# A change to a kernel

A Trainium2 kernel in raw Bass. Each change is traced through the code before it is run; then its result is given, and at the end why.

## The inputs

From the reference program:

~~~python
kernel_name = 'mk_adaln_d1_jaxref_r8_2cc42c'
~~~

The reference program's inputs, by name, type and shape:

~~~text
L0_attn_x: float32 [4, 512, 128]
L0_attn_Wq: float32 [128, 128]
L0_attn_bq: float32 [128]
L0_attn_Wk: float32 [128, 128]
L0_attn_bk: float32 [128]
L0_attn_Wv: float32 [128, 128]
L0_attn_bv: float32 [128]
L0_attn_Wo: float32 [128, 128]
L0_attn_bo: float32 [128]
L0_ffn_Wm: float32 [128, 128]
L0_ffn_bm: float32 [128]
L0_ffn_expert_emb: float32 [16, 16]
L0_ffn_W1: float32 [16, 16, 64]
L0_ffn_b1: float32 [16, 64]
L0_ffn_W2: float32 [16, 64, 16]
L0_ffn_b2: float32 [16, 16]
L0_ffn_Wo: float32 [128, 128]
L0_ffn_bo: float32 [128]
L0_c: float32 [4, 128]
L0_wmod: float32 [128, 768]
~~~

## The kernel

This version passes the check below. Parts that the changes do not touch are left out, as marked.

~~~python
from contextlib import ExitStack
import numpy as np
import concourse.bass as bass
from concourse import mybir
ALU = mybir.AluOpType
ACT = mybir.ActivationFunctionType
AX = mybir.AxisListType
BF16 = mybir.dt.bfloat16
F32 = mybir.dt.float32
P = 128
NB, T, D = 4, 512, 128
TT = T // P
NH, HS = 16, 8
NR = HS // 2
NP = NH // 2
BLK = 64
NS = T // BLK
NG = 2
GP = NP // NG
VW = P // GP
FH, FD, NE, FI = 8, 16, 16, 64
NEP = NE // 2
HR = 32
EPS = 1e-5
SCALE = float(np.float32(1.0) / np.sqrt(np.float32(HS)))
MASKED = -1e30
TAKEN = -3e38
BF16_ONES = float(np.array([0x3F803F80], np.uint32).view(np.float32)[0])
PARTS_L = (0, 0, 0, 1, 1, 2)
PARTS_R = (0, 1, 2, 0, 1, 0)
NC = len(PARTS_L)
SHIFT = 6
TROWS = NC * FD + 3
def columns(*widths):
    out, at = {}, 0
    for name, w in widths:
        out[name] = (at, at + w)
        at += w
    return out, at
A_COLS, A_W = columns(("we", P), ("wd", P), ("wv", D), ("cos", T), ("sin", T), ("be", 1), ("bd", 1),
                      ("cT", NB), ("wmod", 6 * D), ("bv", D))
B_COLS, B_W = columns(("woT", D), ("bout", D), ("wm", D), ("bm", 1), ("emb", D), ("w2", NEP * HR),
                      ("b2", 2), ("wof", 2 * D), ("bof", D), ("sum", HR), ("first", NE), ("keep", 2))
LN_LINKS, ROPE_LINKS, SHIFT_LINKS, NORM_LINKS, SPLIT_LINKS, ROUTE_LINKS = 7, 4, 4, 2, 3, 14
MAX_UNITS = [(s, k, n) for s in reversed(range(NS))
             for n in [min(GP, T // (BLK * (s + 1)))] for k in range(0, GP, n)]
SCORE_UNITS = [(s, 2 * k, 2, 1) for s in range(4) for k in range(2)] + [
    (4, 0, GP, 2), (5, 0, GP, 2), (6, 0, GP, GP), (7, 0, GP, GP)]
NU = len(SCORE_UNITS)
TURN_AT, ROUTE_AT = 16, 20
EARLY = 4
STEPS = [(hp, half) for hp in range(FH // 2) for half in range(2)]
EH = NEP // 2
UNITS = NG * NU + len(STEPS) * EH
RING = 8
CONSUMED = NG * NS + 2 * len(STEPS)
GMS = 2 * FH
HALVES = 2 * len(STEPS)
MAXIMA = [[("max", g, u) for u in range(len(MAX_UNITS))] for g in range(NG)]
MAXIMA = MAXIMA[0] + MAXIMA[1][:6] + [("mT", 0)] + MAXIMA[1][6:] + [("mT", 1)]
CHUNKS = {}
# ... lines 62 to 65 left out
PREPARE = ["xT", "ue", "uo"]
MISC = {"first": PREPARE + ["v0", "v1"] + MAXIMA,
# ... lines 68 to 72 left out
MISC_N = len(MISC["loop"])
MISC_START = {"first": 0, "second": len(MISC["first"]), "loop": len(MISC["first"]) + len(MISC["second"])}
# ... lines 75 to 77 left out
SOFT, EXPERT = NG * NU, len(STEPS) * EH
CONSUMER = {"softmax": [u // NU * NS + SCORE_UNITS[u % NU][0] for u in range(SOFT)],
            "experts": [2 * (u // EH) + 1 for u in range(EXPERT)]}
GROUPS = {"softmax": NG * NS, "experts": 2 * len(STEPS)}
assert SOFT % RING == 0 and EXPERT % RING == 0
def softmax_at(m, turn=None):
    if turn is None and m == 0:
        return 0, 0, None
    b = m - 1 if turn is None else turn
    return UNITS * b + SOFT, CONSUMED * b + GROUPS["softmax"], "experts"
def experts_at(b, last=False):
    if last:
        return UNITS * b + SOFT, CONSUMED * b + GROUPS["softmax"], "experts"
    return UNITS * b + 2 * SOFT, CONSUMED * b + 2 * GROUPS["softmax"], "softmax"
def weighted(n):
    hp, half = STEPS[n // 2]
    return 2 * hp + n % 2, half
Q_BLOCKS = [[(c, 0) for c in range(4)], [(c, 0) for c in range(4, NC)] + [(c, 1) for c in range(NC)]]
STACKED = {"k_dense": 16 * NC, "q_block0": 16 * len(Q_BLOCKS[0]), "q_block1": 16 * len(Q_BLOCKS[1]), "q_dense": 16 * NC, "k_block": 32 * NC}
CREDIT = {
    "misc_read": 2, "ring_read": 2, "nm_ready": NG,
    "k_dense_stacked": STACKED["k_dense"], "q_block0_stacked": 0, "q_block1_stacked": STACKED["q_block1"], "q_dense_stacked": STACKED["q_dense"],
    "k_block_stacked": 0, "shift_stacked0": 96,
    "shift_stacked1": 96, "t_stacked": 16 * NC, "gm_ready0": GMS // 2, "gm_ready1": GMS // 2, "biased": GMS // 2, "stored": 16,
}
def build(nc, x, pack_a, pack_b, w1_rows, shift_ones, out):
    with ExitStack() as ctx:
        def sb(name, shape, dt=F32):
            return ctx.enter_context(nc.sbuf_tensor(name, shape, dt))
        big = ctx.enter_context(nc.psum_tensor("big", [P, 4, T], F32))
        misc = ctx.enter_context(nc.psum_tensor("misc", [P, 2, T], F32))
        acc = ctx.enter_context(nc.psum_tensor("acc", [P, 2, T], F32))
        ca = sb("ca", [P, A_W])
        cb = sb("cb", [P, B_W])
        A = {k: ca[:, a:b] for k, (a, b) in A_COLS.items()}
        B = {k: cb[:, a:b] for k, (a, b) in B_COLS.items()}
        w2 = B["w2"].rearrange("p (e c) -> p e c", e=NEP)
        wof = B["wof"].rearrange("p (k c) -> p k c", k=2)
        xs = sb("xs", [P, NB, TT, D])
        ident = sb("ident", [P, P])
        tabled = sb("tabled", [P, 1])
        marked = sb("marked", [P, 1])
        minus_half = sb("minus_half", [P, TT])
        identb = sb("identb", [P, P], BF16)
        later_key = sb("later_key", [P, BLK], BF16)
        earlier_query = sb("earlier_query", [P, BLK], BF16)
        sil = sb("sil", [P, 3, NB])
        mod = sb("mod", [P, 6, NB])
        modb = sb("modb", [P, 2, 6])
        gate = sb("gate", [P, 2, NB, D])
        wog = sb("wog", [P, D])
        bog = sb("bog", [P, D])
        wofg = sb("wofg", [P, 2, D])
        bofg = sb("bofg", [P, D])
        stats = sb("stats", [P, 2, TT, 6])
        mean = sb("mean", [P, 2, TT])
# ... lines 134 to 141 left out
        qk = [sb(f"qk{j}", [P, T], BF16) for j in range(3)]
        q_dense = sb("q_dense", [P, NP, T], BF16)
        k_dense = sb("k_dense", [P, NP, T], BF16)
        qk_turned = [sb(f"qk_turned{j}", [P, BLK, NS], BF16) for j in range(3)]
        q_block = sb("q_block", [P, NP, 2, BLK * NS], BF16)
        k_block = sb("k_block", [P, NP, 2, BLK * NS], BF16)
        vals = sb("vals", [P, NP, NS, VW])
        mx = sb("mx", [P, NG, GP, NS])
        nm = sb("nm", [GP * NS, NG, 3, P], BF16)
        nmr = sb("nmr", [GP * NS, P])
        ring = sb("ring", [P, RING, 2 * T])
        osb = sb("osb", [P, T])
# ... lines 154 to 172 left out
        combT = sb("combT", [P, 2, T])
        sums = [osb, yT]
        biased = [osb[:, :], yT[:, :]]
        hT2 = rot
        osum = lg[:, :, :].rearrange("p (t h) e -> p t (h e)", t=TT)
        gsign = gm[:, 0, :].rearrange("p (b d) -> p b d", b=NB)
        gabs = [gm[:, 1 + k, :].rearrange("p (b d) -> p b d", b=NB) for k in range(2)]
        silb = gm[:, 3, :].rearrange("p (b d) -> p b d", b=NB)
        w1f = gm[:, 4:6, :].rearrange("p a t -> p (a t)")
        w1p = gm[:, 6, :].bitcast(BF16)
        s = {n: ctx.enter_context(nc.semaphore(n)) for n in (
            "a_loaded", "b_loaded", "x0_loaded", "x_loaded", "w1_loaded", "ones_loaded",
            "zeroed", "cleared", "marks", "tabled", "shapes_ready", "exp_ready", "abs_ready", "sil_ready", "mod_ready",
            "gates_filled", "setup_link", "modb_ready", "w1_ready",
            "var_ready", "pow_ready", "xn_ready", "out_gates", "expert_gates", "xb_ready", "x1b_ready",
            "misc_filled", "misc_read", "ring_filled", "ring_read", "consumed", "acc_read",
            "qk_ready", "qk_turned", "k_dense_stacked", "q_block0_stacked", "q_block1_stacked", "q_dense_stacked", "k_block_stacked", "nm_ready",
            "shift_stacked0", "shift_stacked1", "tp_ready", "t_stacked", "ex_ready", "w_ready",
            "gm_ready0", "gm_ready1", "biased", "stored", "ln_link", "rope_link", "shift_link", "norm_link", "split_link",
            "route_link")}
        w_spread = [ctx.enter_context(nc.semaphore(f"w_spread{k}")) for k in range(GMS)]
        shift_stacked = [s["shift_stacked0"], s["shift_stacked1"]]
        def use_of(here, name):
            return MISC_START[here[0]] + MISC[here[0]].index(name)
        def bank(here, name):
            return misc[:, use_of(here, name) % 2, :]
        def wait_bank_free(eng, here, name):
            eng.wait_ge(s["misc_read"], here[1] * MISC_N + use_of(here, name) + 1)
        def wait_filled(eng, here, name):
            eng.wait_ge(s["misc_filled"], here[1] * MISC_N + use_of(here, name) + 1)
        def wait_read(eng, here, name):
            eng.wait_ge(s["misc_read"], here[1] * MISC_N + use_of(here, name) + 1 + CREDIT["misc_read"])
        def wait_stacked(eng, stack, b):
            name = f"{stack}_stacked"
            if isinstance(b, int) and b * STACKED[stack] + CREDIT[name] == 0:
                return
            eng.wait_ge(s[name], b * STACKED[stack] + CREDIT[name])
        def wait_consumed(eng, phase, c):
            eng.wait_ge(s["consumed"], phase[1] + c + 1)
        def wait_slot_free(eng, kind, phase, u):
            if u >= RING:
                wait_consumed(eng, phase, CONSUMER[kind][u - RING])
            elif phase[2]:
                wait_consumed(eng, phase, CONSUMER[phase[2]][u - RING] - GROUPS[phase[2]])
        def wait_softmax_over(eng, m, turn=None):
            if turn is not None:
                wait_consumed(eng, softmax_at(None, turn), GROUPS["softmax"] - 1)
            elif m:
                wait_consumed(eng, softmax_at(m - 1), GROUPS["softmax"] - 1)
        def block_diagonal(eng, dst, c, a, j, at, stack):
            r = SHIFT + 2 * NR * c + NR * a
            turned = qk_turned[j][at + 32 * a:at + 32 * a + 32, :, :].rearrange("r q s -> r (q s)")
            eng.dma_start(dst[r:r + NR, :, a, :], turned).then_inc(s[f"{stack}_stacked"], 16)
        def wait_weighted(eng, b, n):
            eng.wait_ge(s[f"gm_ready{n % 2}"], b * (GMS // 2) + n // 2 + 1 + GMS // 2)
        def wait_taken(eng, b, n):
            if n % 2:
                eng.wait_ge(s["biased"], b * (GMS // 2) + n // 2 + 1 + GMS // 2)
            else:
                wait_weighted(eng, b, n)
        block = ctx.enter_context(nc.Block())
        @block.sync
        def _(sp):
# ... lines 236 to 242 left out
            for n in ("k_dense_stacked", "q_block1_stacked", "q_dense_stacked", "shift_stacked0", "shift_stacked1", "t_stacked", "stored"):
                sp.sem_inc(s[n], CREDIT[n])
            sp.wait_ge(s["zeroed"], 1)
            sp.dma_start(k_block[0:SHIFT].rearrange("r p a t -> r (p a t)").bitcast(F32), shift_ones).then_inc(s["ones_loaded"], 16)
            def wait_part(link, per, before, b, j):
                if j < 2:
                    sp.wait_ge(s[link], b * per + before + 2 * j + 1)
                else:
                    sp.wait_ge(s["qk_ready" if link == "rope_link" else "tp_ready"], b + 1)
            def dense(dst, parts, at, done, b=None):
                last = -1
                for c, j in sorted(enumerate(parts), key=lambda x: x[1]):
                    if b is not None and j != last:
                        wait_part("rope_link", ROPE_LINKS, 1, b, j)
                        last = j
                    r = SHIFT + 2 * NR * c
                    sp.dma_start(dst[r:r + 2 * NR, :, :], qk[j][at:at + 64, :]).then_inc(s[done], 16)
            def stack_k(b):
                dense(k_dense, PARTS_R, 64, "k_dense_stacked", b)
            def stack_q_block(b):
                sp.wait_ge(s["qk_turned"], 3 * b + 3)
                for c, a in Q_BLOCKS[1]:
                    block_diagonal(sp, q_block, c, a, PARTS_L[c], 0, "q_block1")
            def stack_q(b, turn=None):
                wait_softmax_over(sp, b, turn)
                dense(q_dense, PARTS_L, 0, "q_dense_stacked")
            def stack_shift(b):
                for g in range(NG):
                    sp.wait_ge(s["nm_ready"], b * NG + g + 1 + CREDIT["nm_ready"])
                    for a in range(2):
                        for j in range(3):
                            r = 3 * a + j
                            sp.dma_start(q_dense[r:r + 1, GP * g:GP * g + GP, :],
                                         nm[:, g, j, BLK * a:BLK * a + BLK]).then_inc(shift_stacked[g], 16)
            def stack_tokens(b):
                last = -1
                for c, j in enumerate(PARTS_L):
                    if j != last:
                        wait_part("split_link", SPLIT_LINKS, 0, b, j)
                        last = j
                    sp.dma_start(tstack[FD * c:FD * c + FD, :, :], tp[j][:, :]).then_inc(s["t_stacked"], 16)
            def spread_weights(here):
                wait_read(sp, here, "wT")
                for n in range(GMS):
                    h, half = weighted(n)
                    r = 32 * (h // 2) + 2 * (h % 2) + half
                    src = wT[r:r + 29:4, :].unsqueeze(1).to_broadcast([NE // 2, FD, T])
                    sp.dma_start(gm[:, n, :], src).then_inc(w_spread[n], 16)
            def store(here):
                wait_read(sp, here, "fo")
                ov = out.rearrange("b (t p) d -> b p t d", p=P)
                sp.dma_start(ov[here[1]], osum).then_inc(s["stored"], 16)
            sp.wait_ge(s["cleared"], 2)
            stack_k(0)
            sp.wait_ge(s["zeroed"], 2)
            stack_q_block(0)
            stack_q(0)
# ... lines 300 to 308 left out
                stack_q_block(b + 2)
                spread_weights(here)
                stack_q(b + 2, b)
                stack_shift(b + 2)
                store(here)
            for here in (("late", NB - 2), ("last", NB - 1)):
                stack_tokens(here[1])
                spread_weights(here)
                store(here)
            sp.wait_ge(s["stored"], 16 * NB + CREDIT["stored"])
        @block.gpsimd
        def _(pool):
            for t in (later_key, earlier_query, ident, identb):
                pool.memset(t[:, :], 0.0)
            pool.memset(minus_half[:, :], -0.5).then_inc(s["shapes_ready"], 1)
            pool.wait_ge(s["shapes_ready"], 1)
            for t in (ident, identb):
                pool.affine_select(out=t[:, :], in_=t[:, :], compare_op=ALU.not_equal, fill=1.0, base=0,
                                   pattern=[[-1, P]], channel_multiplier=1).then_inc(s["shapes_ready"], 1)
            for h in range(2):
                rows = slice(BLK * h, BLK * h + BLK)
                pool.wait_ge(s["shapes_ready"], 3 + 2 * h)
                pool.affine_select(out=later_key[rows], in_=later_key[rows], compare_op=ALU.is_ge, fill=MASKED,
                                   base=0, pattern=[[-1, BLK]], channel_multiplier=1).then_inc(s["shapes_ready"], 1)
                pool.affine_select(out=earlier_query[rows], in_=earlier_query[rows], compare_op=ALU.is_ge,
                                   fill=MASKED, base=0, pattern=[[1, BLK]],
                                   channel_multiplier=-1).then_inc(s["shapes_ready"], 1)
            pool.wait_ge(s["shapes_ready"], 7)
            pool.memset(k_block[:].rearrange("r p a t -> r (p a t)").bitcast(F32), 0.0).then_inc(s["zeroed"], 1)
            pool.memset(q_block[:].rearrange("r p a t -> r (p a t)").bitcast(F32), 0.0).then_inc(s["zeroed"], 1)
            pool.wait_ge(s["zeroed"], 2)
            def mark():
                pool.tensor_tensor(marked[:, 0:1], minus_half[:, 0:1], minus_half[:, 1:2], ALU.add)\
                    .then_inc(s["marks"], 1)
            def stack_q(b):
                if not isinstance(b, int):
                    pool.wait_ge(s["marks"], 2 * b)
                pool.wait_ge(s["qk_turned"], 3 * b + 3)
                mark()
                for c, a in Q_BLOCKS[0]:
                    block_diagonal(pool, q_block, c, a, PARTS_L[c], 0, "q_block0")
            K_BLOCKS = [(c, a, j) for c, j in enumerate(PARTS_R) for a in range(2)]
            def stack_k(b, turn=None):
                pool.wait_ge(s["marks"], 2 * b + 1)
                wait_softmax_over(pool, b, turn)
                mark()
            def k_blocks(blocks):
                for c, a, j in blocks:
                    block_diagonal(pool, k_block, c, a, j, 64, "k_block")
            def rsqrt(n, norm):
                pool.wait_ge(s["var_ready"], n + 1)
                pool.tensor_tensor(rpow[:, norm, :], var[:, norm, :], minus_half[:, :], ALU.pow).then_inc(s["pow_ready"], 1)
            def fold_out(b, here=None):
                if here:
                    wait_read(pool, here, "ao")
                ready = s["out_gates"]
                pool.tensor_tensor(wog[:, :], B["woT"], gate[:, 0, b, :], ALU.mult).then_inc(ready, 1)
                pool.tensor_tensor(bog[:, :], B["bout"], gate[:, 0, b, :], ALU.mult).then_inc(ready, 1)
                pool.wait_ge(ready, 2 * b + 2)
                pool.tensor_tensor(xb[:, :, :], xs[:, b, :, :],
                                   bog[:, :].unsqueeze(1).to_broadcast([P, TT, D]), ALU.add).then_inc(s["xb_ready"], 1)
            def fold_experts(here):
                b = here[1]
                pool.wait_ge(s["misc_read"], b * MISC_N + MISC_START[here[0]] + CREDIT["misc_read"])
                ready = s["expert_gates"]
                pool.tensor_tensor(bofg[:, :], B["bof"], gate[:, 1, b, :], ALU.mult).then_inc(ready, 1)
                for k in range(2):
                    pool.tensor_tensor(wofg[:, k, :], wof[:, k, :], gate[:, 1, b, :], ALU.mult).then_inc(ready, 1)
            def add_bias(here):
                b = here[1]
                wait_read(pool, here, "ao")
                pool.wait_ge(s["expert_gates"], 3 * b + 1)
                pool.tensor_tensor(x1b[:, :, :], x1[:, :, :],
                                   bofg[:, :].unsqueeze(1).to_broadcast([P, TT, D]), ALU.add).then_inc(s["x1b_ready"], 1)
            def experts_out(b, blocks=()):
                blocks = list(blocks)
                for n in range(1, GMS, 2):
                    pool.wait_ge(w_spread[n], 16 * b + 32)
                    pool.wait_ge(s["gm_ready1"], b * (GMS // 2) + n // 2 + GMS // 2)
                    wait_taken(pool, b, n)
                    pool.tensor_tensor(gm[:, n, :], biased[n // 2 % 2], gm[:, n, :], ALU.mult).then_inc(s["gm_ready1"], 1)
                    k_blocks(blocks[:2])
                    del blocks[:2]
# ... lines 392 to 419 left out
            fold_out(NB - 1, here)
            add_bias(here)
            experts_out(NB - 2)
            here = ("last", NB - 1)
            fold_experts(here)
            rsqrt(2 * NB - 1, 1)
            add_bias(here)
            experts_out(NB - 1)
        @block.scalar
        def _(act):
            act.sem_inc(s["ring_read"], CREDIT["ring_read"])
            act.sem_inc(s["biased"], CREDIT["biased"])
            act.wait_ge(s["a_loaded"], 16)
            act.activation(sil[:, 0, :], A["cT"], ACT.Exp, scale=-1.0).then_inc(s["exp_ready"], 1)
            act.wait_ge(s["gates_filled"], 1)
            for k in range(2):
                act.activation(gabs[k], big[:, 1 + k, :].rearrange("p (b d) -> p b d", b=NB), ACT.Abs)\
                   .then_inc(s["abs_ready"], 1)
            def transform(kind, phase, u, src, dst, func, scale):
                act.wait_ge(s["ring_filled"], phase[0] + u + 1)
                wait_slot_free(act, kind, phase, u)
                act.activation(dst, src, func, scale=scale).then_inc(s["ring_read"], 1)
            def turn(b):
                for stack in ("q_block0", "q_block1", "k_block"):
                    wait_stacked(act, stack, b)
                act.wait_ge(s["qk_ready"], b + 1)
                for j in range(3):
                    act.copy(qk_turned[j][:, :, :],
                             qk[j][:, :].rearrange("r (s q) -> r q s", q=BLK)).then_inc(s["qk_turned"], 1)
            def softmax(phase, between):
                for u in range(SOFT):
                    if u in between:
                        between[u]()
                    blk, _, n, per = SCORE_UNITS[u % NU]
                    w = per * (T - BLK * blk)
                    src = big[:, 2 * (u % 2):2 * (u % 2) + n // per, 0:w]
                    dst = ring[:, u % RING, 0:w * (n // per)].rearrange("p (k w) -> p k w", w=w)
                    transform("softmax", phase, u, src, dst, ACT.Exp, SCALE)
            def take_sums(phase):
                for g in range(NG):
                    wait_consumed(act, phase, NS * g + NS - 1)
                    act.copy(sums[g][:, :], acc[:, g, :]).then_inc(s["acc_read"], 1)
            def route(here):
                wait_read(act, here, "lg")
                act.activation(ex[:, :, :], lg[:, :, :], ACT.Exp).then_inc(s["ex_ready"], 1)
            def load_table(func):
                act.activation(tabled[:, 0:1], minus_half[:, 0:1], func).then_inc(s["tabled"], 1)
            def add_bias(b, phase, n):
                _, half = weighted(n)
                wait_consumed(act, phase, n)
                wait_weighted(act, b, n - 4)
                act.activation(biased[n // 2 % 2], acc[:, 1, :], ACT.Identity,
                               bias=B["b2"][:, half:half + 1]).then_inc(s["biased"], 1)
            def experts(b, phase):
                act.wait_ge(s["tabled"], 2 * b + 1)
                load_table(ACT.Gelu)
                for u in range(EXPERT):
                    src = big[:, 2 * (u % 2):2 * (u % 2) + 2, :]
                    dst = ring[:, u % RING, :].rearrange("p (k w) -> p k w", k=2)
                    transform("experts", phase, u, src, dst, ACT.Gelu, 1.0)
                    n = u // 2 - 2
                    if u % 2 and n > 0 and n % 2:
                        add_bias(b, phase, n)
                add_bias(b, phase, GMS - 1)
                act.wait_ge(s["tabled"], 2 * b + 2)
                load_table(ACT.Exp)
            act.wait_ge(s["shapes_ready"], 1)
            load_table(ACT.Exp)
            turn(0)
            softmax(softmax_at(0), {TURN_AT: lambda: turn(1)})
            take_sums(softmax_at(0))
            for b in range(NB - 2):
                softmax(softmax_at(None, b), {TURN_AT: lambda: turn(b + 2), ROUTE_AT: lambda: route(("loop", b))})
                take_sums(softmax_at(None, b))
                experts(b, experts_at(b))
            softmax(softmax_at(NB - 1), {ROUTE_AT: lambda: route(("late", NB - 2))})
            take_sums(softmax_at(NB - 1))
            experts(NB - 2, experts_at(NB - 2))
            route(("last", NB - 1))
            experts(NB - 1, experts_at(NB - 1, last=True))
        @block.vector
        def _(dve):
            for n in ("misc_read", "nm_ready", "gm_ready0"):
                dve.sem_inc(s[n], CREDIT[n])
            def links(name, per, b, part=0, parts=1):
                done = [part * (per // parts)]
                def link(ins):
                    done[0] += 1
                    assert done[0] <= (part + 1) * (per // parts)
                    ins.then_inc(s[name], 1)
                    dve.wait_ge(s[name], b * per + done[0])
                return link
            link = links("setup_link", 100, 0)
            for t in (k_dense, q_dense):
                dve.memset(t[:].rearrange("r p t -> r (p t)").bitcast(F32), 0.0).then_inc(s["cleared"], 1)
            link(dve.memset(vals[:].rearrange("q p s w -> q (p s w)"), 0.0))
            dve.wait_ge(s["exp_ready"], 1)
            link(dve.tensor_scalar(sil[:, 1, :], sil[:, 0, :], 1.0, None, ALU.add))
            link(dve.reciprocal(sil[:, 0, :], sil[:, 1, :]))
            link(dve.tensor_tensor(sil[:, 2, :], sil[:, 0, :], A["cT"], ALU.mult))
            dve.tensor_copy(silb, sil[:, 2, :].unsqueeze(2).to_broadcast([P, NB, P])).then_inc(s["sil_ready"], 1)
            dve.wait_ge(s["mod_ready"], 1)
            link(dve.tensor_copy(mod[:].rearrange("p k b -> p (k b)"), big[:, 0, 0:6 * NB]))
            for k in (1, 4):
                link(dve.tensor_scalar(mod[:, k, :], mod[:, k, :], 1.0, None, ALU.add))
            for a in range(2):
                link(dve.memset(vals[BLK * a:BLK * a + BLK, :, :, (HS + 1) * a + HS:(HS + 1) * a + HS + 1], 1.0))
            def fold_gates():
                dve.wait_ge(s["abs_ready"], 2)
                for k in range(2):
                    raw = big[:, 1 + k, :].rearrange("p (b d) -> p b d", b=NB)
                    link(dve.tensor_scalar(gsign, raw, 0.0, 2.0, ALU.is_ge, ALU.mult))
                    link(dve.tensor_scalar(gabs[k], gabs[k], 0.25, None, ALU.max))
                    link(dve.scalar_tensor_tensor(out=gate[:, k, :, :].rearrange("p b d -> p (b d)"),
                                                  in0=gm[:, 0, :], scalar=-1.0, in1=gm[:, 1 + k, :],
                                                  op0=ALU.add, op1=ALU.mult))
                dve.sem_inc(s["gates_filled"], 1)
            def cut_weights():
                link(dve.memset(tstack[96:P].rearrange("r h t -> r (h t)").bitcast(F32),
                                BF16_ONES))
                dve.wait_ge(s["b_loaded"], 16)
                dve.wait_ge(s["w1_loaded"], 16)
                less1, less2 = B["keep"][:, 0:1], B["keep"][:, 1:2]
                link(dve.tensor_copy(w1p, w1f))
                link(dve.scalar_tensor_tensor(out=w1f, in0=w1p, scalar=less1, in1=w1f, op0=ALU.mult, op1=ALU.add))
                link(dve.tensor_copy(w1p, w1f))
                link(dve.scalar_tensor_tensor(out=w1s[:, :], in0=w1p, scalar=less2, in1=w1f, op0=ALU.mult, op1=ALU.add))
                dve.sem_inc(s["w1_ready"], 1)
# ... lines 548 to 562 left out
            def normalise(src, n, norm, link):
# ... lines 564 to 573 left out
                ins.then_inc(s["xn_ready"], 1)
            def modulate(norm, dst, here, unit, n):
                scale, shift = modb[:, norm, 3 * norm + 1:3 * norm + 2], modb[:, norm, 3 * norm:3 * norm + 1]
                dve.wait_ge(s["modb_ready"], n + 1)
                wait_filled(dve, here, unit)
                dve.tensor_scalar(dst[:, :], bank(here, unit), scale, shift, ALU.mult, ALU.add).then_inc(s["misc_read"], 1)
            def cut(src, parts, link, done):
                link(dve.tensor_copy(parts[0][:, :], src))
                link(dve.tensor_tensor(rest[:, :], src, parts[0][:, :], ALU.subtract))
                link(dve.tensor_copy(parts[1][:, :], rest[:, :]))
                dve.tensor_tensor(parts[2][:, :], rest[:, :], parts[1][:, :], ALU.subtract).then_inc(s[done], 1)
            def rotate(here, b):
# ... lines 586 to 596 left out
                cut(rot[:, :], qk, link, "qk_ready")
            def values(here, b, turn=None):
                wait_softmax_over(dve, b, turn)
                for k in range(2):
                    unit = f"v{k}"
                    wait_filled(dve, here, unit)
                    src = bank(here, unit).rearrange("q (s p a d) -> q s p a d", s=4, p=NP, a=2)
                    bv = A["bv"].rearrange("q (p a d) -> q p a d", p=NP, a=2)
                    for a in range(2):
                        h = slice(BLK * a, BLK * a + BLK)
                        dst = vals[h, :, 4 * k:4 * k + 4, (HS + 1) * a:(HS + 1) * a + HS]
                        ins = dve.tensor_tensor(
                            dst.rearrange("q p s d -> q s p d"), src[h, :, :, a, :],
                            bv[h, :, a, :].unsqueeze(1).to_broadcast([BLK, 4, NP, HS]), ALU.add)
                    ins.then_inc(s["misc_read"], 1)
            def maximum(here, g, u):
                blk, k, n = MAX_UNITS[u]
                w = BLK * (blk + 1)
                unit = ("max", g, u)
                wait_filled(dve, here, unit)
                src = bank(here, unit)[:, 0:n * w].rearrange("p (n w) -> p n w", w=w)
                dve.tensor_reduce(mx[:, g, k:k + n, blk], src, AX.X, ALU.max).then_inc(s["misc_read"], 1)
            def maxima(here, b, uses):
                for use in uses:
                    if use[0] == "max":
                        maximum(here, *use[1:])
                    else:
                        shift(here, b, use[1])
# ... lines 625 to 636 left out
            def divide(here, m, g):
                link = links("norm_link", NORM_LINKS, m, g, NG)
                unit = ("oT", g)
                wait_filled(dve, here, unit)
                rows = bank(here, unit).rearrange("p (k c) -> p k c", c=VW)[:, :, 0:2 * (HS + 1)]
                rows = rows.rearrange("p k (a d) -> p k a d", a=2)
                link(dve.reciprocal(rden[:, g], rows[:, :, :, HS]))
                dve.tensor_tensor(y[:, :, g], rows[:, :, :, 0:HS].rearrange("p (t k) a d -> p t k a d", k=GP),
                                  rden[:, g].rearrange("p (t k) a -> p t k a", k=GP).unsqueeze(4)
                                  .to_broadcast([P, TT, GP, 2, HS]),
                                  ALU.mult).then_inc(s["misc_read"], 1)
            def turn_output(here):
                wait_filled(dve, here, "yT")
                dve.tensor_copy(yT[:, :], bank(here, "yT")).then_inc(s["misc_read"], 1)
            def residual(here):
                dve.wait_ge(s["xb_ready"], here[1] + 1)
                wait_filled(dve, here, "ao")
                dve.tensor_tensor(x1[:].rearrange("p t d -> p (t d)"), bank(here, "ao"),
                                  xb[:].rearrange("p t d -> p (t d)"), ALU.add).then_inc(s["misc_read"], 1)
                wait_read(dve, here, "ao")
            def tokens(here):
                b = here[1]
                link = links("split_link", SPLIT_LINKS, b)
                wait_filled(dve, here, "tT")
                dve.tensor_scalar(tf[:, :], bank(here, "tT"), B["bm"], None, ALU.add).then_inc(s["misc_read"], 1)
                wait_read(dve, here, "tT")
                dve.wait_ge(s["t_stacked"], 16 * NC * b + CREDIT["t_stacked"])
                cut(tf[:, :], tp, link, "tp_ready")
# ... lines 665 to 668 left out
                def wide(t):
                    return t[:, :].unsqueeze(2).to_broadcast([P, n, NE])
# ... lines 671 to 699 left out
            def take_weights(here):
                wait_filled(dve, here, "wT")
                for k in range(GMS):
                    dve.wait_ge(w_spread[k], 16 * here[1] + 16)
                dve.tensor_copy(wT[:, :], bank(here, "wT")).then_inc(s["misc_read"], 1)
            def comb(here, k):
                wait_filled(dve, here, f"cb{k}")
                dve.tensor_copy(combT[:, k, :], bank(here, f"cb{k}")).then_inc(s["misc_read"], 1)
            def experts_out(here, phase, ahead=False):
                b = here[1]
                for n in range(GMS):
# ... lines 711 to 791 left out
            experts_out(here, experts_at(NB - 1, last=True))
        @block.tensor
        def _(pe):
            def matmul(dst, lhsT, rhs, start=True, stop=True):
                return pe.matmul(dst, lhsT, rhs, start=start, stop=stop)
            pe.wait_ge(s["a_loaded"], 16)
            pe.wait_ge(s["sil_ready"], 1)
            for k in range(6):
                ins = matmul(big[:, 0, NB * k:NB * k + NB], A["wmod"][:, D * k:D * k + D], sil[:, 2, :])
            ins.then_inc(s["mod_ready"], 1)
            for k, at in enumerate((2, 5)):
                for b in range(NB):
                    ins = matmul(big[:, 1 + k, D * b:D * b + D], silb[:, b, :], A["wmod"][:, D * at:D * at + D])
            ins.then_inc(s["gates_filled"], 1)
            pe.wait_ge(s["shapes_ready"], 7)
            def filled(ins):
                ins.then_inc(s["misc_filled"], 1)
            def transposed(here, unit, tiles):
                wait_bank_free(pe, here, unit)
                for t, src in enumerate(tiles):
                    ins = pe.transpose(bank(here, unit)[0:P, P * t:P * t + P], src, ident[:, :])
                filled(ins)
            def norm1(here, n):
                pe.wait_ge(s["xn_ready"], n + 1)
                transposed(here, "xT", [xn[:, t, :] for t in range(TT)])
            def project(here):
                wait_read(pe, here, "xT")
                for unit, w in (("ue", "we"), ("uo", "wd")):
                    wait_bank_free(pe, here, unit)
                    filled(matmul(bank(here, unit), A[w], hT[:, :]))
            def values(here):
                for k in range(2):
                    unit = f"v{k}"
                    wait_bank_free(pe, here, unit)
                    for j in range(4):
                        at = BLK * (4 * k + j)
                        for a in range(2):
                            ins = matmul(bank(here, unit)[BLK * a:BLK * a + BLK, D * j:D * j + D], hT[:, at:at + BLK], A["wv"])
                    filled(ins)
            def blocks(stack, p, blk):
                return stack[:, p, :, :].rearrange("r a t -> r (a t)")[:, blk:2 * T:NS]
            def maxima(here, uses):
                for use in uses:
                    wait_bank_free(pe, here, use)
                    dst = bank(here, use)
                    g = use[1]
                    if use[0] == "mT":
                        wait_read(pe, here, ("max", g, len(MAX_UNITS) - 1))
                        filled(pe.transpose(dst[0:GP * NS, 0:P], mx[:, g].rearrange("p k s -> p (k s)"), ident[:, :]))
                        continue
                    blk, k, n = MAX_UNITS[use[2]]
                    w, at = BLK * (blk + 1), BLK * blk
                    for j in range(n):
                        p = GP * g + k + j
                        matmul(dst[:, w * j:w * j + w], blocks(q_block, p, blk), k_dense[:, p, 0:w], stop=False)
                        ins = matmul(dst[:, w * j + at:w * j + w], identb[:, :], later_key[:, :], start=False)
                    filled(ins)
            def scores(phase, u):
                g = u // NU
                blk, k0, n, per = SCORE_UNITS[u % NU]
                w, at = T - BLK * blk, BLK * blk
                pe.wait_ge(s["ring_read"], phase[0] + u + 1)
                for j in range(n):
                    p = GP * g + k0 + j
                    bk, col = 2 * (u % 2) + j // per, (j % per) * w
                    matmul(big[:, bk, col:col + w], blocks(k_block, p, blk), q_dense[:, p, at:T], stop=False)
                    ins = matmul(big[:, bk, col:col + BLK], identb[:, :], earlier_query[:, :], start=False)
                ins.then_inc(s["ring_filled"], 1)
            def weigh(m, phase, g, blk):
                units = [u for u in range(NU) if SCORE_UNITS[u][0] == blk]
                pe.wait_ge(s["ring_read"], phase[0] + g * NU + units[-1] + 1 + CREDIT["ring_read"])
                w = T - BLK * blk
                if blk == 0 and phase[2]:
                    pe.wait_ge(s["acc_read"], NG * m)
                    wait_taken(pe, m - 1, g - 2)
                for k in range(GP):
                    u = next(x for x in units if SCORE_UNITS[x][1] <= k < SCORE_UNITS[x][1] + SCORE_UNITS[x][2])
                    at = (k - SCORE_UNITS[u][1]) * w
                    ins = matmul(acc[VW * k:VW * k + VW, g, BLK * blk:T], vals[:, GP * g + k, blk, :],
                                 ring[:, (g * NU + u) % RING, at:at + w], start=(blk == 0), stop=(blk == NS - 1))
                ins.then_inc(s["consumed"], 1)
            def sums_out(here, m, g):
                pe.wait_ge(s["acc_read"], NG * m + g + 1)
                transposed(here, ("oT", g), [sums[g][:, P * t:P * t + P] for t in range(TT)])
            def early_scores(m, phase, k):
                if k == 0:
                    wait_stacked(pe, "q_dense", m + 1)
                    wait_stacked(pe, "k_block", m + 1)
                    pe.wait_ge(shift_stacked[0], 96 * (m + 1) + CREDIT["shift_stacked0"])
                for u in range(EARLY // 2 * k, EARLY // 2 * (k + 1)):
                    scores(phase, u)
            def softmax(m, phase, between):
                late = []
                for g in range(NG):
                    if g:
                        pe.wait_ge(shift_stacked[g], 96 * (m + 1) + CREDIT["shift_stacked0"])
                    for blk in range(NS):
                        for u in range(NU):
                            if SCORE_UNITS[u][0] == blk and (g or u >= EARLY):
                                scores(phase, g * NU + u)
                        if late:
                            weigh(m, phase, *late.pop())
                        late.append((g, blk))
                        if (g, blk) in between:
                            between[g, blk]()
                weigh(m, phase, *late.pop())
            def turn_output(here):
                transposed(here, "yT", [y[:, t].rearrange("p g k a d -> p (g k a d)") for t in range(TT)])
            def project_out(here):
                wait_bank_free(pe, here, "ao")
                wait_read(pe, here, "yT")
                pe.wait_ge(s["out_gates"], 2 * here[1] + 2)
                for t in range(TT):
                    ins = matmul(bank(here, "ao")[:, D * t:D * t + D], yT[:, P * t:P * t + P], wog[:, :])
                filled(ins)
            def turn_residual(here, n):
                pe.wait_ge(s["xn_ready"], n + 1)
                transposed(here, "x1T", [xn[:, t, :] for t in range(TT)])
            def tokens(here):
                wait_bank_free(pe, here, "tT")
                wait_read(pe, here, "x1T")
                filled(matmul(bank(here, "tT"), B["wm"], hT2[:, :]))
            def logits(here):
                wait_bank_free(pe, here, "lg")
                wait_read(pe, here, "tT")
                for t in range(TT):
                    ins = matmul(bank(here, "lg")[:, P * t:P * t + P], tf[:, P * t:P * t + P], B["emb"])
                filled(ins)
            def routed(here):
                pe.wait_ge(s["w_ready"], here[1] + 1)
                transposed(here, "wT", [second[:, FH * t:FH * t + FH, :].rearrange("p h e -> p (h e)") for t in range(TT)])
            def hidden(phase, step, e):
                hp, half = STEPS[step]
                u = EH * step + e
                pe.wait_ge(s["ring_read"], phase[0] + u + 1)
                at = 2 * FI * (EH * half + e)
                for k in range(2):
                    ins = matmul(big[:, 2 * (u % 2) + k, :], w1s[:, at:at + 2 * FI], tstack[:, 2 * hp + k, :])
                ins.then_inc(s["ring_filled"], 1)
            def outputs(b, phase, sums_read, step, k):
                hp, half = STEPS[step]
                u0 = EH * step
                n = 2 * step + k
                pe.wait_ge(s["ring_read"], phase[0] + u0 + EH + CREDIT["ring_read"])
                pe.wait_ge(s["acc_read"], sums_read)
                wait_taken(pe, b, n - 2)
                for e in range(EH):
                    ins = matmul(acc[HR * e:HR * e + HR, n % 2, :], w2[:, EH * half + e, :],
                                 ring[:, (u0 + e) % RING, T * k:T * k + T])
                ins.then_inc(s["consumed"], 1)
            def combine(here, k):
# ... lines 943 to 951 left out
                filled(ins)
            def experts(here, phase, sums_read, ahead=False, next_sums=None):
                b = here[1]
                pe.wait_ge(s["t_stacked"], 16 * NC * (b + 1) + CREDIT["t_stacked"])
                for t in range(HALVES + 2):
# ... lines 957 to 966 left out
                    maxima(here, units[2:])
                    if t == 0 and next_sums is not None:
                        sums_out(here, next_sums, 0)
                    if t == 2:
                        routed(here)
                        if next_sums is not None:
                            sums_out(here, next_sums, 1)
                        if ahead:
                            values(here)
                            wait_stacked(pe, "k_dense", b + 3)
                            wait_stacked(pe, "q_block0", b + 3)
                            wait_stacked(pe, "q_block1", b + 3)
# ... lines 979 to 981 left out
                if ahead:
                    maxima(here, CHUNKS[HALVES + 1])
                    early_scores(b + 2, softmax_at(None, b + 1), 0)
                combine(here, 1)
                if ahead:
                    early_scores(b + 2, softmax_at(None, b + 1), 1)
                wait_bank_free(pe, here, "fo")
                pe.wait_ge(s["expert_gates"], 3 * b + 3)
                wait_read(pe, here, "cb1")
                for t in range(TT):
                    for k in range(2):
                        ins = matmul(bank(here, "fo")[:, D * t:D * t + D], combT[:, k, P * t:P * t + P], wofg[:, k, :],
                                     start=(k == 0), stop=(k == 1))
                filled(ins)
            here = ("first", 0)
            norm1(here, 0)
            project(here)
            values(here)
            for stack in ("k_dense", "q_block0", "q_block1"):
                wait_stacked(pe, stack, 1)
            maxima(here, MAXIMA)
            pe.wait_ge(s["ones_loaded"], 16)
            pe.wait_ge(s["gates_filled"], 2)
            for k in range(2):
                early_scores(0, softmax_at(0), k)
            here = ("second", 0)
            softmax(0, softmax_at(0), {(0, 3): lambda: norm1(here, 1), (0, 4): lambda: project(here)})
            for g in range(NG):
                sums_out(here, 0, g)
            values(here)
            for stack in ("k_dense", "q_block0", "q_block1"):
                wait_stacked(pe, stack, 2)
            maxima(here, MAXIMA)
            for k in range(2):
                early_scores(1, softmax_at(1), k)
            pe.wait_ge(s["w1_ready"], 1)
            for b in range(NB - 2):
                here = ("loop", b)
                turn_output(here)
                softmax(b + 1, softmax_at(None, b), {
                    (0, 0): lambda: project_out(here), (0, 3): lambda: norm1(here, 2 * b + 2),
                    (0, 4): lambda: project(here), (0, 6): lambda: turn_residual(here, 2 * b + 3),
# ... lines 1024 to 1038 left out
def lay_out(i):
    f = np.float32
    def col(v):
        return np.asarray(v, f).reshape(-1, 1)
    def rows(v, n=P):
        return np.broadcast_to(np.asarray(v, f).reshape(1, -1), (n, np.size(v)))
    heads = np.array([(2 * p + a) * HS + 2 * r for a in range(2) for r in range(NR) for p in range(NP)])
    wq, wk = np.asarray(i["L0_attn_Wq"]).T, np.asarray(i["L0_attn_Wk"]).T
    bq, bk = np.asarray(i["L0_attn_bq"]), np.asarray(i["L0_attn_bk"])
# ... lines 1048 to 1091 left out
def kernel(**inputs):
    import concourse.bacc as bacc
    from concourse.bass_utils import run_bass_kernel_spmd
    nc = bacc.Bacc("TRN2", target_bir_lowering=False, num_devices=1)
    arrays, args = {}, []
    for name, a in lay_out(inputs).items():
        arrays[f"in_{name}"] = np.ascontiguousarray(a)
        args.append(nc.dram_tensor(f"in_{name}", a.shape, mybir.dt.from_np(a.dtype), kind="ExternalInput").ap())
    out = nc.dram_tensor("out", (NB, T, D), F32, kind="ExternalOutput").ap()
    build(nc, *args, out)
    r = run_bass_kernel_spmd(nc, [arrays], core_ids=[0])
    return r.results[0]["out"]
~~~

## The check

Each version is built for the chip and then run in the instruction-level simulator with its race detector on. The run must end, and the outputs must be finite and agree with the reference within bounds. A version can fail by a data race, a semaphore race, a deadlock, NaN or inf, wrong values, a read of memory that it has not written, or a refusal by the build. The simulator fills memory that was never written with NaN and refuses most reads of bytes that still belong to an earlier tile. The race detector takes semaphore waits and drains, with what follows from them, as order. Queue order serves between TensorE's matmuls and transposes, except in the row-tile case below; on another engine it does not order a compute instruction's write after an earlier compute instruction's read, whatever the distance. It also counts as data races, when nothing orders them, two engines on one PSUM bank and 32-partition quadrant, reads included; two matmuls from different row tiles of one tiling mode into one bank and quadrant; and two Pool instructions in which different Q7 cores both read or both write the same 16 partitions, the cores being counted from each operand's start partition. A wait on an engine's compute instruction covers its earlier compute instructions. Most reads of SBUF or PSUM bytes last written under another tensor's name are refused, padding included.

## Change 1, to the kernel above

~~~diff
--- before.py
+++ after.py
@@ -118,7 +118,7 @@
         tabled = sb("tabled", [P, 1])
         marked = sb("marked", [P, 1])
         minus_half = sb("minus_half", [P, TT])
-        identb = sb("identb", [P, P], BF16)
+        identb = sb("identb", [P, BLK], BF16)
         later_key = sb("later_key", [P, BLK], BF16)
         earlier_query = sb("earlier_query", [P, BLK], BF16)
         sil = sb("sil", [P, 3, NB])
@@ -182,7 +182,7 @@
         w1p = gm[:, 6, :].bitcast(BF16)
         s = {n: ctx.enter_context(nc.semaphore(n)) for n in (
             "a_loaded", "b_loaded", "x0_loaded", "x_loaded", "w1_loaded", "ones_loaded",
-            "zeroed", "cleared", "marks", "tabled", "shapes_ready", "exp_ready", "abs_ready", "sil_ready", "mod_ready",
+            "zeroed", "cleared", "marks", "tabled", "shapes_ready", "masks_laid", "exp_ready", "abs_ready", "sil_ready", "mod_ready",
             "gates_filled", "setup_link", "modb_ready", "w1_ready",
             "var_ready", "pow_ready", "xn_ready", "out_gates", "expert_gates", "xb_ready", "x1b_ready",
             "misc_filled", "misc_read", "ring_filled", "ring_read", "consumed", "acc_read",
@@ -318,24 +318,23 @@
             sp.wait_ge(s["stored"], 16 * NB + CREDIT["stored"])
         @block.gpsimd
         def _(pool):
-            for t in (later_key, earlier_query, ident, identb):
+            for t in (later_key, earlier_query, identb, ident):
                 pool.memset(t[:, :], 0.0)
             pool.memset(minus_half[:, :], -0.5).then_inc(s["shapes_ready"], 1)
             pool.wait_ge(s["shapes_ready"], 1)
-            for t in (ident, identb):
-                pool.affine_select(out=t[:, :], in_=t[:, :], compare_op=ALU.not_equal, fill=1.0, base=0,
-                                   pattern=[[-1, P]], channel_multiplier=1).then_inc(s["shapes_ready"], 1)
-            for h in range(2):
-                rows = slice(BLK * h, BLK * h + BLK)
-                pool.wait_ge(s["shapes_ready"], 3 + 2 * h)
-                pool.affine_select(out=later_key[rows], in_=later_key[rows], compare_op=ALU.is_ge, fill=MASKED,
-                                   base=0, pattern=[[-1, BLK]], channel_multiplier=1).then_inc(s["shapes_ready"], 1)
-                pool.affine_select(out=earlier_query[rows], in_=earlier_query[rows], compare_op=ALU.is_ge,
-                                   fill=MASKED, base=0, pattern=[[1, BLK]],
-                                   channel_multiplier=-1).then_inc(s["shapes_ready"], 1)
-            pool.wait_ge(s["shapes_ready"], 7)
-            pool.memset(k_block[:].rearrange("r p a t -> r (p a t)").bitcast(F32), 0.0).then_inc(s["zeroed"], 1)
-            pool.memset(q_block[:].rearrange("r p a t -> r (p a t)").bitcast(F32), 0.0).then_inc(s["zeroed"], 1)
+            rows = slice(BLK, P)
+            pool.affine_select(out=later_key[rows], in_=later_key[rows], compare_op=ALU.is_ge, fill=MASKED,
+                               base=0, pattern=[[-1, BLK]], channel_multiplier=1).then_inc(s["shapes_ready"], 1)
+            pool.affine_select(out=identb[rows], in_=identb[rows], compare_op=ALU.not_equal, fill=1.0, base=0,
+                               pattern=[[-1, BLK]], channel_multiplier=1).then_inc(s["shapes_ready"], 1)
+            pool.affine_select(out=earlier_query[rows], in_=earlier_query[rows], compare_op=ALU.is_ge,
+                               fill=MASKED, base=0, pattern=[[1, BLK]],
+                               channel_multiplier=-1).then_inc(s["shapes_ready"], 1)
+            pool.affine_select(out=ident[:, :], in_=ident[:, :], compare_op=ALU.not_equal, fill=1.0, base=0,
+                               pattern=[[-1, P]], channel_multiplier=1).then_inc(s["shapes_ready"], 1)
+            pool.wait_ge(s["shapes_ready"], 5)
+            pool.memset(k_block[0:BLK].rearrange("r p a t -> r (p a t)").bitcast(F32), 0.0).then_inc(s["zeroed"], 1)
+            pool.memset(q_block[0:BLK].rearrange("r p a t -> r (p a t)").bitcast(F32), 0.0).then_inc(s["zeroed"], 1)
             pool.wait_ge(s["zeroed"], 2)
             def mark():
                 pool.tensor_tensor(marked[:, 0:1], minus_half[:, 0:1], minus_half[:, 1:2], ALU.add)\
@@ -429,6 +428,12 @@
         def _(act):
             act.sem_inc(s["ring_read"], CREDIT["ring_read"])
             act.sem_inc(s["biased"], CREDIT["biased"])
+            def lay_masks(dense, later, block):
+                act.copy(dense[BLK:P].rearrange("r p (s t) -> r (p s) t", t=BLK),
+                         later[BLK:P].unsqueeze(1).to_broadcast([BLK, NP * NS, BLK])).then_inc(s["masks_laid"], 1)
+                act.copy(block[BLK:P].rearrange("r p a (q s) -> r (p a) q s", s=NS),
+                         identb[BLK:P].unsqueeze(1).unsqueeze(3).to_broadcast([BLK, 2 * NP, BLK, NS]))\
+                   .then_inc(s["masks_laid"], 1)
             act.wait_ge(s["a_loaded"], 16)
             act.activation(sil[:, 0, :], A["cT"], ACT.Exp, scale=-1.0).then_inc(s["exp_ready"], 1)
             act.wait_ge(s["gates_filled"], 1)
@@ -483,9 +488,11 @@
                 add_bias(b, phase, GMS - 1)
                 act.wait_ge(s["tabled"], 2 * b + 2)
                 load_table(ACT.Exp)
-            act.wait_ge(s["shapes_ready"], 1)
+            act.wait_ge(s["shapes_ready"], 5)
             load_table(ACT.Exp)
+            lay_masks(k_dense, later_key, q_block)
             turn(0)
+            lay_masks(q_dense, earlier_query, k_block)
             softmax(softmax_at(0), {TURN_AT: lambda: turn(1)})
             take_sums(softmax_at(0))
             for b in range(NB - 2):
@@ -511,7 +518,7 @@
                 return link
             link = links("setup_link", 100, 0)
             for t in (k_dense, q_dense):
-                dve.memset(t[:].rearrange("r p t -> r (p t)").bitcast(F32), 0.0).then_inc(s["cleared"], 1)
+                dve.memset(t[0:BLK].rearrange("r p t -> r (p t)").bitcast(F32), 0.0).then_inc(s["cleared"], 1)
             link(dve.memset(vals[:].rearrange("q p s w -> q (p s w)"), 0.0))
             dve.wait_ge(s["exp_ready"], 1)
             link(dve.tensor_scalar(sil[:, 1, :], sil[:, 0, :], 1.0, None, ALU.add))
@@ -803,7 +810,7 @@
                 for b in range(NB):
                     ins = matmul(big[:, 1 + k, D * b:D * b + D], silb[:, b, :], A["wmod"][:, D * at:D * at + D])
             ins.then_inc(s["gates_filled"], 1)
-            pe.wait_ge(s["shapes_ready"], 7)
+            pe.wait_ge(s["shapes_ready"], 5)
             def filled(ins):
                 ins.then_inc(s["misc_filled"], 1)
             def transposed(here, unit, tiles):
@@ -830,6 +837,11 @@
                     filled(ins)
             def blocks(stack, p, blk):
                 return stack[:, p, :, :].rearrange("r a t -> r (a t)")[:, blk:2 * T:NS]
+            def scored(dst, block, dense, free, diagonal):
+                if free is not None:
+                    at, w = free
+                    matmul(dst[:, at:at + w], block[0:BLK], dense[0:BLK, at:at + w])
+                return matmul(dst[:, diagonal:diagonal + BLK], block, dense[:, diagonal:diagonal + BLK])
             def maxima(here, uses):
                 for use in uses:
                     wait_bank_free(pe, here, use)
@@ -843,8 +855,8 @@
                     w, at = BLK * (blk + 1), BLK * blk
                     for j in range(n):
                         p = GP * g + k + j
-                        matmul(dst[:, w * j:w * j + w], blocks(q_block, p, blk), k_dense[:, p, 0:w], stop=False)
-                        ins = matmul(dst[:, w * j + at:w * j + w], identb[:, :], later_key[:, :], start=False)
+                        ins = scored(dst[:, w * j:w * j + w], blocks(q_block, p, blk), k_dense[:, p, 0:w],
+                                     (0, at) if blk else None, at)
                     filled(ins)
             def scores(phase, u):
                 g = u // NU
@@ -854,8 +866,8 @@
                 for j in range(n):
                     p = GP * g + k0 + j
                     bk, col = 2 * (u % 2) + j // per, (j % per) * w
-                    matmul(big[:, bk, col:col + w], blocks(k_block, p, blk), q_dense[:, p, at:T], stop=False)
-                    ins = matmul(big[:, bk, col:col + BLK], identb[:, :], earlier_query[:, :], start=False)
+                    ins = scored(big[:, bk, col:col + w], blocks(k_block, p, blk), q_dense[:, p, at:T],
+                                 (BLK, w - BLK) if w > BLK else None, 0)
                 ins.then_inc(s["ring_filled"], 1)
             def weigh(m, phase, g, blk):
                 units = [u for u in range(NU) if SCORE_UNITS[u][0] == blk]
@@ -999,8 +1011,10 @@
             values(here)
             for stack in ("k_dense", "q_block0", "q_block1"):
                 wait_stacked(pe, stack, 1)
+            pe.wait_ge(s["masks_laid"], 2)
             maxima(here, MAXIMA)
             pe.wait_ge(s["ones_loaded"], 16)
+            pe.wait_ge(s["masks_laid"], 4)
             pe.wait_ge(s["gates_filled"], 2)
             for k in range(2):
                 early_scores(0, softmax_at(0), k)
~~~

### Trace

1. The hunks, in order.
- `identb` shrinks to `[P, BLK]` bf16.
- New semaphore `masks_laid`.
- Pool setup: masks and `identb` are built on rows 64..127 only; `shapes_ready` ends at 5; `k_block`, `q_block` are zeroed on rows 0..63 only.
- ACT gains `lay_masks`: two copies into rows 64..127 of a dense and a block stack, each +1 on `masks_laid`.
- ACT waits `shapes_ready` 5 and lays masks before and after `turn(0)`.
- DVE clears rows 0..63 of `k_dense`, `q_dense`.
- PE waits `shapes_ready` 5.
- New `scored`: a 64-row matmul on `free` columns, a 128-row matmul on the diagonal columns.
- `maxima` (`misc`) and `scores` (`big`) call `scored`.
- PE waits `masks_laid` 2 and 4.

2. `shapes_ready`: one memset plus four selects give 5. Pool, ACT and PE wait for 5, the full count, so no subset of increments meets it. The removed waits on 3, 5, 7 separated the two row halves and go with the loop.

3. Do the four selects race on Pool? Counted from each start partition, the three on rows 64..127 have cores 0..3 on partitions 64..127, while the `ident` select starts at 0 and has cores 4..7 there. No wait lies between them. Their bytes are in different tensors. The rule speaks of "the same 16 partitions", though, and the old code kept a wait between the half loops while letting equal-start selects run together. In the old code `3 + 2 * h` at h=0 separated the full-height selects from rows 0..63 (same core mapping), and at h=1 separated rows 0..63 from rows 64..127, where cores 0..3 touch disjoint partitions both times. In the new code `earlier_query[rows]` (cores 0..3 on 64..127) is directly followed by `ident[:, :]` (cores 4..7 on 64..127), both reading and both writing. Taken literally, the rule is met: different cores, same 16 partitions, no wait. Whether it also needs shared bytes is not stated. The Trainium skill, "GPSIMD Engine Reference", says consecutive Pool instructions are no barrier between cores, but its hazard concerns reading what another core wrote, which needs shared bytes. This stays open as a possible race. The memsets before are closed by `pool.wait_ge(s["shapes_ready"], 1)`, and those after by the wait on 5.

4. Who writes each stack row before PE reads it? Data rows: `r = SHIFT + 2 * NR * c` gives 6 for c=0 and 46 for c=5, ending at row 53; block rows end at 6+40+4+3 = 53. Shift rows are 0..5. All lie within 0..63, zeroed by the narrowed memsets. Rows 64..127 come only from `lay_masks`. The DMAs and ACT copies touch disjoint partitions. The first copies follow `act.wait_ge(s["shapes_ready"], 5)`. PE reads `k_dense`/`q_block` after `masks_laid` 2, and `q_dense`/`k_block` after 4; only ACT increments it. Every byte read has a writer under its own name.

5. Deadlock? `turn(0)` waits on `qk_ready` 1, fed by PE `project`, which precedes both new waits. `masks_laid` 4 needs only `turn(0)` to issue. No cycle forms.

6. Values. `identb[64+r, q]` is 1 at r = q, the channel counted as in the old h=1 mask. `q_block` free index is `a*512 + q*8 + s`; `blocks` takes `blk::8`, so column m = a*64+q. Row 64+r of the stationary is 1 where q = r. `k_dense[64+r, p, s*64+t] = later_key[64+r, t]`. The diagonal output gains `later_key[q, t]` for both a, as the old `identb` matmul gave. In `maxima`, blk=7: w=512, at=448, free (0,448), diagonal 448..511. In `scores`, blk=0: free (64,448), diagonal 0..63; blk=7: w=64, no free part. Free columns use rows 0..63, which carry no mask. Columns are covered once.

7. Written-bits: every matmul now has `start=True, stop=True` on disjoint columns. The Trainium skill, "PSUM — Partial Sum Buffer", says a start clears bits over the bank, not data, and overwrites its own columns. No group accumulates in these banks, so earlier columns survive.

8. Row tiles in `scored`. The free matmul has `block[0:BLK]` and `dense[0:BLK, ...]`, both starting at partition 0, K=64, 128 output partitions: row tile 0. The diagonal matmul starts at partition 0 with K=128. Both write one bank, all four quadrants, without a wait. Are they "different row tiles of one tiling mode"? All 64-row matmuls sit at row 0; none starts at 64. The 128-row ones are the full-array mode, also row 0. For unit (4,0,4,2) of `scores`, bank 0 gets free, diagonal, free, diagonal: modes alternate, the row position never changes. The rule is not met, and queue order serves between these TensorE writes. The last matmul returned carries `ring_filled` or `misc_filled`, and a wait on it covers the earlier ones. Operand starts at 0 are legal tile positions.

9. Legality of the ACT copies. First copy: out `[64, 64, 64]`, input broadcast with step 0 in the middle, two free dims, start partition 64 for both. Second copy: out `r (p a) q s` is `[64, 16, 64, 8]`, three free dims; `(p a)` merges since p steps 1024 and a steps 512. The input has free steps 0, 1, 0. The element count is 8192 per partition, within the 64K free limit for SBUF that the Trainium skill, "ScalarE: Activation LUTs", gives. Partition dim is dim 0 in each. bf16 to bf16 keeps -1e30 finite. Three free dims plus partitions appear already in the DVE operands; for ACT the passing code shows at most two, a small residual build risk.

10. ACT neighbours. `load_table` writes `tabled`, `turn` writes `qk_turned` and reads `qk`; neither shares bytes with the mask copies. The two `lay_masks` calls share only reads of `identb`. Later batches never rewrite rows 64..127, so the masks persist, and no write follows PE's reads there.

11. Memsets on `[0:BLK]` with bitcast: rows of 16384 and 8192 bytes, whole words. `zeroed` and `cleared` keep their counts of 2; `shift_ones` into `k_block[0:SHIFT]` still follows `zeroed` 1. SBUF use shrinks by 128 bytes per partition.

12. Weighing. Counts, coverage, values and PSUM bits close. The open item is step 3. The Pool rule counts both-read and both-write pairs, which points to partitions and cores more than to a data dependence; yet accesses to separate tensors share no memory. One fact from the old code bears on it: its `wait_ge(..., 3)` at h=0 and `7` before the `k_block` memsets guard no shared bytes at all. The wait on 7 separates rows 64..127 selects (cores 0..3) from full-height memsets of other tensors (cores 4..7 on those partitions), and the wait on 3 keeps the `ident` selects covered before h=1. Those waits only make sense if the rule ignores tensors. The new order keeps the wait on 5 for the memsets but places the `ident` select unguarded right after three selects starting at 64. That pair occurs on every schedule, at the very start of the run. The forecast is a data race on Pool between the `earlier_query[rows]` group and the `ident` select; a pass follows if the rule needs shared bytes.

Verdict before the run: it fails with a data race (chance of passing: 40 in 100).

### Result

The version failed with a data race.

~~~text
RaceCondition: Serialization hazard (Pool instruction with Q7 core 0 reading SBUF partitions 64-79 then Pool instruction with Q7 core 4 reading SBUF partitions 64-79): the earlier instruction is Pool instruction #13 and engine Pool is only synchronized with Pool instructions through #9 when the current instruction issues; two Q7 cores both reading, or both writing, the same 16 SBUF partitions at the same time can corrupt data and hang the Pool engine (seen on trn2 hardware). Make the Pool engine wait for the earlier instruction's completion before it issues the current one.
Earlier instruction:
I-352 :  PL TensorScalarAffineSelect out=[dt.bfloat16@earlier_query_set+4096:[[64, 64], [1, 64]]] in=[R[Pool_val_-246811958_353], dt.bfloat16@earlier_query_set+4096:[[64, 64], [1, 64]]] base=0 pattern=[[1, 64]] channel_multiplier=-1 compare_op=AluOpType.is_ge fill_value=nan  update:S[shapes_ready]++1
Current instruction:
I-355 :  PL TensorScalarAffineSelect out=[dt.float32@ident_set:[[128, 128], [1, 128]]] in=[R[Pool_val_1065353216_356], dt.float32@ident_set:[[128, 128], [1, 128]]] base=0 pattern=[[-1, 128]] channel_multiplier=1 compare_op=AluOpType.not_equal fill_value=nan  update:S[shapes_ready]++1
~~~

## Trying a fix

Step 3 found it: instruction #13 is the `earlier_query[rows]` select, with core 0 on partitions 64-79; the current one is the `ident` select, with core 4 there. Pool is synchronized only through #9. A wait for `shapes_ready` 4 must stand between them.

~~~diff
--- before.py
+++ after.py
@@ -331,4 +331,5 @@
                                fill=MASKED, base=0, pattern=[[1, BLK]],
                                channel_multiplier=-1).then_inc(s["shapes_ready"], 1)
+            pool.wait_ge(s["shapes_ready"], 4)
             pool.affine_select(out=ident[:, :], in_=ident[:, :], compare_op=ALU.not_equal, fill=1.0, base=0,
                                pattern=[[-1, P]], channel_multiplier=1).then_inc(s["shapes_ready"], 1)
~~~

One memset and three selects bring `shapes_ready` to 4, so the wait covers every select that starts at partition 64; the fifth increment is ordered after it. The later Pool memsets start at partition 0, as `ident` does. No cycle forms, since all four increments come from earlier Pool instructions. What remains is a second fault that the stop hid: the four-dimensional ACT copies or the mixed 64-row and 128-row matmuls. That risk looks modest. Chance of passing: 83 in 100.

The patched version passed the check.

The run confirms that the wait on 4 removes the reported race and that no second fault stops the check; the patched version was not run on a chip. It cures the fault, keeps the whole change and gives up only the overlap of `ident` with the selects before it.

## Why change 1 failed

The deciding rule is the message's: two Q7 cores may not both read or both write the same 16 partitions unordered, even in different tensors. In the original kernel the wait on `3 + 2 * h` at h=1 ordered the full-height `ident` and `identb` selects before the half-height selects on the upper rows, and the wait on 7 ordered those before the full-height memsets.

The message reports corruption and hangs seen on trn2; this kernel on a chip is not run.

The trace in hindsight. The forecast before the change was right. Step 3 named the reported pair; the result settles its doubt: shared bytes are not needed.

Step 2 is false in "waits on 3, 5, 7 separated the two row halves": only 5 did; 3 followed the `ident`/`identb` selects, 7 preceded the memsets.

Step 7 is false in "No group accumulates in these banks": the `fo` matmuls accumulate in `misc` with `start=(k == 0)`. The same lines make its "every matmul now has `start=True, stop=True`" too wide; it holds for the matmuls of `scored`.

Step 6 is inexact in "gains `later_key[q, t]`": the row is `later_key[64+q, t]`, since rows 0..63 of `later_key` stay zero after the change.

Step 5 rested on `rotate`, most of which is left out. Step 12's "only make sense if the rule ignores tensors" was a guess, and it does not fit the wait on 3: the selects on both sides of that wait start at partition 0, and the wait on 5 alone would cover the `ident` selects before h=1. The question of step 8 and the doubt of step 9 concern lines that the patched version keeps, which settles them for the check only.

To carry over. When Pool instructions are reordered or narrowed to a partition range, map Q7 cores to partitions from each operand's start partition for every pair with no wait between them, whatever the tensors. A full-height instruction and one that starts at partition 64 put different cores on the partitions that they share; where both read or both write there, they need a completion wait or an explicit drain between them to pass this check.
